# A change to a kernel

A Trainium2 kernel in raw Bass for eight cores. Each change is traced through the code before it is run; then its result is given, and at the end why.

## The inputs

From the reference program:

~~~python
kernel_name = 'mk_sandwich_d1_jaxref_2048_765626'
def setup_inputs(seed: int = 0):
    np.random.seed(seed)
    _w = jnp.asarray
    def _L0_attn_setup():
        import jax, jax.numpy as jnp
        import numpy as np
        D_MODEL = 2048
        N_HEADS = 16
        HEAD_DIM = D_MODEL // N_HEADS
        B, T = (2, 2048)
        key = jax.random.key(seed)
        ks = jax.random.split(key, 9)
        s = 0.02
        x = jax.random.normal(ks[0], (B, T, D_MODEL), dtype=jnp.float32)
        Wq = jax.random.normal(ks[1], (N_HEADS, D_MODEL, HEAD_DIM), dtype=jnp.float32) * s
        bq = jax.random.normal(ks[2], (N_HEADS, HEAD_DIM), dtype=jnp.float32) * s
        Wk = jax.random.normal(ks[3], (N_HEADS, D_MODEL, HEAD_DIM), dtype=jnp.float32) * s
        bk = jax.random.normal(ks[4], (N_HEADS, HEAD_DIM), dtype=jnp.float32) * s
        Wv = jax.random.normal(ks[5], (N_HEADS, D_MODEL, HEAD_DIM), dtype=jnp.float32) * s
        bv = jax.random.normal(ks[6], (N_HEADS, HEAD_DIM), dtype=jnp.float32) * s
        Wo = jax.random.normal(ks[7], (D_MODEL, D_MODEL), dtype=jnp.float32) * s
        bo = jax.random.normal(ks[8], (D_MODEL,), dtype=jnp.float32) * s
        return {'x': x, 'Wq': Wq, 'bq': bq, 'Wk': Wk, 'bk': bk, 'Wv': Wv, 'bv': bv, 'Wo': Wo, 'bo': bo}
    _L0_attn_in = _L0_attn_setup()
    def _L0_ffn_setup():
        import jax, jax.numpy as jnp
        import numpy as np
        EPS = 1e-07
        def per_token_quant_int8(x, eps=EPS):
            absmax = jnp.max(jnp.abs(x), axis=-1, keepdims=True)
            scale = jnp.maximum(absmax, eps) / 127.0
            q = jnp.clip(jnp.round(x / scale), -128, 127).astype(jnp.int8)
            return (q, scale)
        key = jax.random.key(seed)
        k1, k2, k3, k4 = jax.random.split(key, 4)
        B, S, IN, OUT = (4, 4096, 2048, 2048)
        x = jax.random.normal(k1, (B, S, IN), dtype=jnp.float32)
        weight = jax.random.randint(k2, (OUT, IN), -127, 128, dtype=jnp.int32).astype(jnp.int8)
        w_scale = jax.random.uniform(k3, (OUT, 1), dtype=jnp.float32) * 0.01 + 0.0001
        bias = jax.random.normal(k4, (OUT,), dtype=jnp.float32)
        return {'x': x, 'weight': weight, 'w_scale': w_scale, 'bias': bias}
    _L0_ffn_in = _L0_ffn_setup()
    _d = {
        "L0_attn_x": _L0_attn_in["x"],
        "L0_attn_Wq": _L0_attn_in["Wq"],
        "L0_attn_bq": _L0_attn_in["bq"],
        "L0_attn_Wk": _L0_attn_in["Wk"],
        "L0_attn_bk": _L0_attn_in["bk"],
        "L0_attn_Wv": _L0_attn_in["Wv"],
        "L0_attn_bv": _L0_attn_in["bv"],
        "L0_attn_Wo": _L0_attn_in["Wo"],
        "L0_attn_bo": _L0_attn_in["bo"],
        "L0_ffn_weight": _L0_ffn_in["weight"],
        "L0_ffn_w_scale": _L0_ffn_in["w_scale"],
        "L0_ffn_bias": _L0_ffn_in["bias"],
    }
    _x0 = _d["L0_attn_x"]
    _d["L0_attn_x"] = jax.random.normal(jax.random.fold_in(jax.random.key(seed), 1), (4, 4096, 2048), dtype=_x0.dtype)
    del _x0
    return _d
~~~

## The kernel

This version passes the check below. Parts that the changes do not touch are left out, as marked.

~~~python
import contextlib
import numpy as np
import ml_dtypes
import concourse.bass as bass
import concourse.mybir as mybir
from concourse.bass_utils import run_bass_kernel_spmd
F32 = mybir.dt.float32
BF16 = mybir.dt.bfloat16
I8 = mybir.dt.int8
ALU = mybir.AluOpType
AF = mybir.ActivationFunctionType
AX = mybir.AxisListType
LN_EPS = 1e-5
Q_EPS = 1e-7
ROUND = 12582912.0
T, C, H, D = 4096, 2048, 16, 128
NT = T // 128
KC = C // 128
NG = 4
SCALE = float(D) ** -0.5
LAG = 3
END = 10
RP = 16
SB = 10
V2_AT = 10
class Plan:
# ... lines 27 to 31 left out
        self.NQ = sum(n for _, n in queries)
# ... lines 33 to 40 left out
        self.N = len(self.steps)
# ... lines 42 to 55 left out
        self.NB = sum(self.ends)
# ... lines 57 to 80 left out
        last = LAG + 6
# ... lines 82 to 108 left out
        self.kq_end = [1 + self.job_no[("kq", h, self.NJ - 1)] for h in range(H)]
# ... lines 110 to 118 left out
    def bound_due(self, g):
        for h in (g // self.N + 1, g // self.N):
            i = g - (h - 1) * self.N
            if 1 <= h < H and i in self.bound_at:
                return h, self.bound_at[i]
        return None
    def comb_due(self, g):
        for h in (g // self.N, g // self.N - 1):
            i = g - h * self.N
            if 0 <= h < H and i in self.comb_at:
                return h, self.comb_at.index(i)
        return None
    def split_due(self, g):
        for h in (g // self.N, g // self.N - 1):
            i = g - h * self.N
            if 0 <= h < H and i in self.split_at:
                return h, self.split_at.index(i)
        return None
    def copy_due(self, g):
        for h in (g // self.N, g // self.N - 1):
            i = g - h * self.N - LAG
            if self.copies and 0 <= h < H and i in self.first[1:]:
                return h, self.first.index(i) - 1
        return None
    def bounded_before(self, h, j):
        kind = self.jobs[j][0]
        before = [(g, i) for g in (h - 1, h) for i in self.bounds
                  if g >= 0 and self.bounds[i][0] == kind and (g, i) < (h, j)]
        return max(before) if before else None
    def xt(self, t, kc):
        a, n = next((a, n) for a, n in self.chunks if a <= t < a + n)
        return a * 128 * KC + kc * n * 128 + (t - a) * 128
    def frees(self, lo, hi):
        of = [j for j, (kind, c) in enumerate(self.jobs)
              for a, n in [(self.queries if kind == "q" else self.chunks)[c]]
              for x, m in self.chunks if x <= a < x + m
              if x * 128 * KC < hi and (x + m) * 128 * KC > lo]
        return max(of) if of else None
EVEN = [(0, 3), (3, 3), (6, 3), (9, 4), (13, 4), (17, 4)]
PLANS = [
# ... lines 159 to 169 left out
NKM = max(p.NK for p in PLANS)
NQM = max(p.NQ for p in PLANS)
NCM = max(p.NC for p in PLANS)
KQ = max(p.NK + p.NQ for p in PLANS) * 128
SEMS = (["id_in", "const_in", "cst", "wqk0", "wqk1"]
        + ["wv%d%d" % (s, k) for s in range(2) for k in range(4)] + ["bv%d" % g for g in range(NG)]
        + ["x_in%d" % i for i in range(3)]
        + ["bn_a", "ve_a", "sd_a", "rs_a", "nm_a", "ln_a", "tp_mm", "tp_ev"]
        + ["job_mm", "job_ev"] + ["vs%d" % i for i in range(4)] + ["vl0", "vl1"]
        + ["sq_ok", "misc_mm", "misc_rd", "kr_ok", "km_ok", "bt_ok", "pw_ok", "negb_ok"]
        + ["s_mm", "exp_ok", "mask_ok", "pv_mm", "den_mm", "hi_ok", "lo_ok", "rec_ok", "yc_ok", "y_ev"]
        + ["ys%d" % i for i in range(4)]
        + ["wo%d" % i for i in range(4)] + ["w8%d" % i for i in range(4)]
        + ["cw_in", "cf_in", "bo_in", "bo_a", "bo_ok", "yj0", "yj1", "xc0", "xc1", "xc2", "xc3"]
        + ["o_mm", "bn_o", "bn_c", "bn_l", "ag_a", "ag_c", "mv_c", "ve_c", "sd_c", "rs_c", "nm_c",
           "ln2", "x1_ok", "ln3", "am_ok", "sc_ok", "rc_ok", "qt_ok", "qn_ok", "qx0", "qx1",
           "f_mm", "f_ev", "fb_ok", "ln4", "res_ok", "tl_f", "tl_b", "ln5", "tl_ok",
           "out0", "out1", "out2", "out3", "out_l"])
class Seen:
    def __init__(self, eng, sems):
        self.eng, self.sems, self.top = eng, sems, {}
    def wait_ge(self, name, value):
        if value > self.top.get(name, 0):
            self.top[name] = value
            self.eng.wait_ge(self.sems[name], value)
def build_nc():
# ... lines 196 to 198 left out
    def dram(name, shape, dtype, kind=None):
        return (nc.dram_tensor(name, shape, dtype, kind=kind) if kind else
                nc.dram_tensor(name, shape, dtype)).ap()
# ... lines 202 to 210 left out
    wsc_b = dram("wsc_b", [128, C], F32, "ExternalInput")
    fbias_b = dram("fbias_b", [128, C], F32, "ExternalInput")
# ... lines 213 to 217 left out
    with contextlib.ExitStack() as top:
        S = {k: top.enter_context(nc.semaphore(k)) for k in SEMS}
        base = 8448
        area = base + 2 * KC * T
        KB = 1024
        def at(name, shape, dtype, off):
            return nc.alloc_sbuf_tensor_at(name, shape, dtype, offset=off)
        xT = at("xT", [128, KC * T], BF16, base)
        small = area
# ... lines 227 to 229 left out
        ones = at("ones", [128, 128], BF16, small + 768)
        sel2 = at("sel2", [128, 128], BF16, small + 1024)
        sel4 = at("sel4", [128, 128], BF16, small + 1280)
        bqk = at("bqk", [128, 2 * H], F32, small + 1536)
        bn6 = at("bn6", [128, 4, 6], F32, small + 1664)
        mv = at("mv", [128, 2], F32, small + 1760)
        c_ve = at("c_ve", [128, 1], F32, small + 1792)
        c_sd = at("c_sd", [128, 1], F32, small + 1824)
        c_rs = at("c_rs", [128, 4], F32, small + 1856)
        c_nm = at("c_nm", [128, 4], F32, small + 1888)
        kr = at("kr", [128, 2], F32, small + 1920)
        kq4 = at("kq4", [128, 4], F32, small + 1952)
        km1 = at("km1", [128, 1], F32, small + 1984)
# ... lines 243 to 254 left out
        eps = at("eps", [128, 1], F32, small + 2464)
        A = area + 3 * KB
# ... lines 257 to 268 left out
        hi = at("hi", [128, 512], BF16, A + 48 * KB)
        lo = at("lo", [128, 512], BF16, A + 49 * KB)
        P = at("P", [128, RP, 512], BF16, A + 50 * KB)
        rb = at("rb", [128, 512], F32, A + 66 * KB)
        even = PLANS[0].NK * 256
        ysb = [at("ysb%d" % p, [128, 512], F32, A + 8 * KB * p + even) for p in range(2)]
        x1 = [at("x1_0", [128, C], F32, A), at("x1_1", [128, C], F32, A + 8 * KB),
              at("x1_2", [128, C], F32, A + 24 * KB), at("x1_3", [128, C], F32, A + 56 * KB)]
        wrk = at("wrk", [128, C], F32, A + 16 * KB)
        yj = at("yj", [128, 2, H, 128], BF16, A + 32 * KB)
        bohl = at("bohl", [128, C], BF16, A + 40 * KB)
        qn = at("qn", [128, C], BF16, A + 44 * KB)
        fo = at("fo", [128, C], F32, A + 48 * KB)
        qx0 = at("qx0", [128, KC, 128], BF16, A + 64 * KB)
# ... lines 283 to 285 left out
        wsc = at("wsc", [128, C], F32, A + 68 * KB)
        fb = at("fb", [128, C], F32, A + 76 * KB)
        bof = at("bof", [128, C], F32, A + 68 * KB)
        ob = [at("ob0", [128, C], F32, A + 68 * KB), at("ob1", [128, C], F32, A + 76 * KB)]
        bn_o = [at("bno%d" % j, [128, 4, 6], F32, area + 2688 + 96 * j) for j in range(2)]
        bhi = at("bhi", [128, C], BF16, A + 44 * KB)
        with nc.psum_tensor("tp", [128, 4, 1024], BF16) as tp:
            pass
        ps = top.enter_context(nc.psum_tensor("ps", [128, 8, 512], F32))
        S_BANK, Y_BANK, DEN, MISC, JOB = 0, 2, 4, 5, 6
        def xt_cols(pl, t0, n, kc):
            o = pl.xt(t0, kc)
            return xT[:, o:o + n * 128]
        def xt_half(pl, t, u):
            n = (pl.xt(t, 1) - pl.xt(t, 0)) // 128
            o = pl.xt(t, 8 * u)
            first = next(a for a, m in pl.chunks if a <= t < a + m)
            o -= (t - first) * 128
            return xT[:, o:o + 8 * n * 128].rearrange("p (k n) -> p k n", n=n * 128)[
                :, :, (t - first) * 128:(t - first) * 128 + 128]
        def k_cols(pl, h, a, n):
            return kq[h % 2][:, a * 128:(a + n) * 128]
        def q_cols(pl, h, a, n):
            o = (pl.NK + a - pl.q0) * 128
            return kq[h % 2][:, o:o + n * 128]
        def wo_cols(n, kc):
            o = (7 - n) * KC * 512 + kc * 512
            return xT[:, o:o + 512]
        def w8_cols(n, kc):
            o = (3 - n) * KC * 512 + kc * 512
            return xT[:, o:o + 512]
        def qx(pl, j):
            return qx1[j - pl.NQ + 2] if j >= pl.NQ - 2 else qx0
        def ffn(pl, j):
            return fo1 if j == pl.NQ - 2 else fo
        def tile_order(pl):
            order = []
            for j in range(2, pl.NQ):
                order += [("o", j), ("f", j - 2)]
            return order + [("f", pl.NQ - 2), ("f", pl.NQ - 1)]
        def sync_program(sp, pl):
            w = Seen(sp, S)
            NK, NQ, NC, N = pl.NK, pl.NQ, pl.NC, pl.N
            def load_y(j):
                c = next(c for c, (a, m) in enumerate(pl.queries) if j < a - pl.q0 + m)
                if j >= 2:
                    w.wait_ge("o_mm", 4 * (j - 1))
                else:
                    w.wait_ge("s_mm", (H - 1) * N)
                for i in range(4):
                    w.wait_ge("ys%d" % i, 16 * len(range(i, (H - 1) * NC + c + 1, 4)))
                sp.dma_start(out=yj[:, j % 2, :, :], in_=yt_h[j, :, :, :]
                             ).then_inc(S["yj%d" % (j % 2)], 16)
            def load_xc(j):
                if j >= 4:
                    w.wait_ge("out%d" % (j % 4), 16 * (j // 4))
                if j == 0:
                    w.wait_ge("y_ev", H * NC - 1)
                t = pl.q0 + j
                sp.dma_start(out=x1[j % 4][:, :], in_=x_seq[t * 128:(t + 1) * 128, :]
                             ).then_inc(S["xc%d" % (j % 4)], 16)
            def transpose(j):
                w.wait_ge("qn_ok", j + 1)
                if j >= NQ - 2:
                    w.wait_ge("o_mm", 4 * NQ)
                elif j >= 1:
                    w.wait_ge("f_mm", 4 * j)
                else:
                    w.wait_ge("y_ev", H * NC)
                sp.dma_start_transpose(out=qx(pl, j)[:, :, :], in_=qn[:, :]
                                       ).then_inc(S["qx%d" % (j % 2)], 16)
            def load_x(t):
                if t >= 3:
                    w.wait_ge("ln_a", t - 2)
                sp.dma_start(out=xin[:, t % 3, :], in_=x_seq[t * 128:(t + 1) * 128, :]
                             ).then_inc(S["x_in%d" % (t % 3)], 16)
            def store_v(g, t):
                n = pl.v_no[(g, t)]
                w.wait_ge("job_ev", pl.job_no[("v", g, t)] + 1)
                sp.dma_start(out=v_g[g, t * 128:(t + 1) * 128, :], in_=vst[:, n % 4, :]
                             ).then_inc(S["vs%d" % (n % 4)], 16)
            def load_bv(g):
                sp.dma_start(out=bvb[:, g * 512:(g + 1) * 512], in_=bv_b[:, g * 512:(g + 1) * 512]
                             ).then_inc(S["bv%d" % g], 16)
# ... lines 370 to 393 left out
            for h in range(H):
                if h >= 1 and h + 1 < H:
                    load_v(sp, w, pl, h + 1)
                if h == H - 2:
                    w.wait_ge("job_mm", pl.kq_end[H - 2])
                    sp.dma_start(out=bof[0:1, :], in_=bo_row).then_inc(S["bo_in"], 16)
                    sp.dma_start(out=bof[32:33, :], in_=bo_row).then_inc(S["bo_in"], 16)
                for c, (a, m) in enumerate(pl.queries):
                    n = h * pl.NC + c
                    if h == H - 1 and c == NC - 1:
                        load_xc(0)
                        load_y(2)
                    w.wait_ge("y_ev", n + 1)
                    sp.dma_start(
                        out=yt_h[a - pl.q0:a - pl.q0 + m, :, h, :].rearrange("t d q -> d t q"),
                        in_=yT[:, n % 4, 0:m * 128].rearrange("d (t q) -> d t q", q=128)
                        ).then_inc(S["ys%d" % (n % 4)], 16)
                    if h == H - 1 and c == 0:
                        load_y(0)
                        load_y(1)
            w.wait_ge("pv_mm", H * N)
            load_xc(1)
            for i in range(4):
                w.wait_ge("ys%d" % i, 16 * len(range(i, H * NC, 4)))
            load_xc(2)
            w.wait_ge("den_mm", H * pl.NB)
            load_xc(3)
            w.wait_ge("ln2", 1)
            sp.dma_start(out=wsc[:, :], in_=wsc_b).then_inc(S["cw_in"], 16)
            for j in range(1, NQ):
                if j + 2 < NQ:
                    load_y(j + 2)
                transpose(j - 1)
                if j == 1:
                    w.wait_ge("ln2", 2)
                    sp.dma_start(out=fb[:, :], in_=fbias_b).then_inc(S["cf_in"], 16)
                if j == NQ - 1:
                    transpose(j)
                if j >= 2:
                    store_out(sp, w, j - 2)
                if 2 <= j < NQ - 2:
                    load_xc(j + 2)
            store_out(sp, w, NQ - 2)
            for n in range(4):
                w.wait_ge("tl_ok", n + 1)
                sp.dma_start(out=out_t[(NQ - 1) * 128:NQ * 128, n * 512:(n + 1) * 512],
                             in_=x1[(NQ - 1) % 4][:, n * 512:(n + 1) * 512]
# ... lines 441 to 444 left out
        def load_v(sp, w, pl, h):
            g, p = h // 4, h % 2
            last = max(pl.v_no[(g, t)] for t in range(pl.NK))
            for i in range(4):
                w.wait_ge("vs%d" % i, 16 * len(range(i, last + 1, 4)))
            if h < 2:
                w.wait_ge("job_mm", pl.v_end[2])
            else:
                w.wait_ge("pv_mm", (h - 1) * pl.N)
            sp.dma_start(out=v_sb[p][:, 0:pl.NK, :],
                         in_=v_g[g, 0:pl.NK * 128, (h % 4) * 128:(h % 4) * 128 + 128]
                         .rearrange("(t p) d -> p t d", p=128)).then_inc(S["vl%d" % p], 16)
        def store_out(sp, w, j):
            w.wait_ge("res_ok", j + 1)
            sp.dma_start(out=out_t[j * 128:(j + 1) * 128, :], in_=x1[j % 4][:, :]
                         ).then_inc(S["out%d" % (j % 4)], 16)
        def gpsimd_program(g, pl):
            w = Seen(g, S)
            NC, N = pl.NC, pl.N
            def load_wv(grp, k):
                s = grp % 2
                g.dma_start(out=wv[s][:, 4 * k:4 * k + 4, :],
                            in_=wv_p[grp, :, k * 2048:(k + 1) * 2048]
                            ).then_inc(S["wv%d%d" % (s, k)], 16)
            def load_wqk(h):
                p = 0 if h == 0 else (h - 1) % 2
                if h == 1:
                    w.wait_ge("job_mm", pl.kq_end[0])
                if h == 2:
                    w.wait_ge("job_ev", pl.v_end[3])
                    for i in range(4):
                        w.wait_ge("vs%d" % i, 16 * len(range(i, NG * pl.NK, 4)))
                if h >= 3:
                    w.wait_ge("job_mm", pl.kq_end[h - 2])
                g.dma_start(out=wqk[p][:, 0, :, :], in_=wq_p[h, :, :]).then_inc(S["wqk%d" % p], 16)
                g.dma_start(out=wqk[p][:, 1, :, :], in_=wk_p[h, :, :]).then_inc(S["wqk%d" % p], 16)
# ... lines 481 to 557 left out
        def tensor_program(pe, pl):
            w = Seen(pe, S)
            NK, NQ, NJ, NC, N = pl.NK, pl.NQ, pl.NJ, pl.NC, pl.N
            def transposes(t):
                w.wait_ge("ln_a", t + 1)
                for u in (2 * t, 2 * t + 1):
                    if u >= 4:
                        w.wait_ge("tp_ev", u - 3)
                    for k in range(8):
                        kc = (u % 2) * 8 + k
                        mm = pe.transpose(tp[:, u % 4, k * 128:(k + 1) * 128],
                                          xln[:, t % 2, kc * 128:(kc + 1) * 128], ident[:, :])
                    mm.then_inc(S["tp_mm"], 1)
            def open_job(job):
                if job >= 2:
                    w.wait_ge("job_ev", job - 1)
                return JOB + job % 2
            def v_job(grp, t):
                b = open_job(pl.job_no[("v", grp, t)])
                w.wait_ge("tp_ev", 2 * t + 2)
                for kc in range(KC):
                    w.wait_ge("wv%d%d" % (grp % 2, kc // 4), 16 * (grp // 2 + 1))
                    mm = pe.matmul(ps[:, b, :], xt_cols(pl, t, 1, kc), wv[grp % 2][:, kc, :],
                                   start=(kc == 0), stop=(kc == KC - 1))
                mm.then_inc(S["job_mm"], 1)
# ... lines 583 to 596 left out
            def open_misc(*use):
                if pl.misc[use] >= 1:
                    w.wait_ge("misc_rd", pl.misc[use])
# ... lines 600 to 614 left out
            def scores(s):
                h, i = s // N, s % N
                c, v, kt, q0, _ = pl.steps[i]
                a, n = pl.queries[c]
                if v == 0:
                    j = max(pl.job_of[("q", c)], pl.last_k)
                    w.wait_ge("job_ev", pl.job_no[("kq", h, j)] + 1)
                if s >= 2:
                    w.wait_ge("exp_ok", s - 1)
                pe.matmul(ps[:, S_BANK + s % 2, q0 * 128:n * 128], k_cols(pl, h, kt, 1),
                          q_cols(pl, h, a + q0, n - q0), start=True, stop=True
                          ).then_inc(S["s_mm"], 1)
# ... lines 627 to 655 left out
            def combine(h, c):
                sel = sel1 if pl.groups[c] == 1 else sel4
                m = 128 * pl.queries[c][1]
                w.wait_ge("lo_ok", h * NC + c + 1)
                open_misc("comb", h, c)
                pe.matmul(ps[:, MISC, 0:m], sel[:, :], hi[:, 0:m], start=True, stop=False)
                pe.matmul(ps[:, MISC, 0:m], sel[:, :], lo[:, 0:m], start=False, stop=True
                          ).then_inc(S["misc_mm"], 1)
# ... lines 664 to 721 left out
            for kind, j in tile_order(pl):
                if kind == "o":
# ... lines 724 to 726 left out
                    else:
                        w.wait_ge("ln2", j)
                    for n in range(4):
                        if j == 2 and n == 2:
# ... lines 731 to 733 left out
                        for hc in range(H):
                            mm = pe.matmul(ps[:, n, :], yj[:, j % 2, hc, :], wo_cols(n, hc),
                                           start=False, stop=(hc == H - 1))
                        mm.then_inc(S["o_mm"], 1)
                else:
                    w.wait_ge("qx%d" % (j % 2), 16 * (j // 2 + 1))
                    if j == 0:
                        w.wait_ge("lo_ok", H * NC)
                        w.wait_ge("misc_rd", len(pl.misc))
                        w.wait_ge("job_ev", pl.kq_end[H - 1] + 8)
                    if j == NQ - 1:
                        w.wait_ge("ln2", NQ)
                    for n in range(4):
                        w.wait_ge("w8%d" % n, 16)
# ... lines 748 to 752 left out
                                           start=(kc == 0), stop=(kc == KC - 1))
                        mm.then_inc(S["f_mm"], 1)
        def scalar_program(a, pl):
            w = Seen(a, S)
            NK, NQ, NC, N = pl.NK, pl.NQ, pl.NC, pl.N
            for t in range(NK):
                w.wait_ge("ve_a", t + 1)
                if t >= 1:
                    w.wait_ge("rs_a", t)
                a.activation(c_sd[:, :], c_ve[:, :], AF.Sqrt).then_inc(S["sd_a"], 1)
                w.wait_ge("nm_a", t + 1)
                if t >= 2:
                    w.wait_ge("tp_mm", 2 * (t - 1))
                w.wait_ge("x_in%d" % (t % 3), 16 * (t // 3 + 1))
                a.activation(xln[:, t % 2, :], xin[:, t % 3, :], AF.Identity,
                             bias=c_nm[:, t % 4:t % 4 + 1], scale=c_rs[:, t % 4:t % 4 + 1]
                             ).then_inc(S["ln_a"], 1)
                for u in (2 * t, 2 * t + 1):
                    w.wait_ge("tp_mm", u + 1)
                    a.activation(xt_half(pl, t, u % 2),
                                 tp[:, u % 4, :].rearrange("p (k n) -> p k n", n=128), AF.Copy
                                 ).then_inc(S["tp_ev"], 1)
            def copy_values(h, c):
                n, m = h * NC + c, 128 * pl.queries[c][1]
                w.wait_ge("pv_mm", h * N + pl.first[c + 1])
                if n >= 2:
                    w.wait_ge("y_ev", n - 1)
                a.activation(ysb[n % 2][:, 0:m], ps[:, Y_BANK + n % 2, 0:m], AF.Copy
                             ).then_inc(S["yc_ok"], 1)
            for s in range(H * N):
# ... lines 783 to 791 left out
                else:
                    r = s - RP
                    w.wait_ge("pv_mm", r + 1)
                    w.wait_ge("den_mm", (r // N) * pl.NB + pl.batch[r % N] + 1)
                k = (h % 2) * NC + c
                a.activation(P[:, s % RP, q0 * 128:m], ps[:, S_BANK + s % 2, q0 * 128:m],
                             AF.Exp, bias=negb[:, k:k + 1], scale=SCALE).then_inc(S["exp_ok"], 1)
                if pl.copy_due(s):
                    copy_values(*pl.copy_due(s))
            def deviation(i):
                w.wait_ge("ve_c", i + 1)
                if i >= 1:
                    w.wait_ge("rs_c", i)
                a.activation(c_sd[:, :], c_ve[:, :], AF.Sqrt).then_inc(S["sd_c"], 1)
            def quantize(j):
                w.wait_ge("rc_ok", j + 1)
                a.activation(wrk[:, :], wrk[:, :], AF.Identity, bias=rnd[:, :],
                             scale=d_rc[:, j % 2:j % 2 + 1]).then_inc(S["qt_ok"], 1)
            def last_norm(j, i):
                deviation(i)
                w.wait_ge("nm_c", i + 1)
                w.wait_ge("fb_ok", 4 * j + 4)
                a.activation(ffn(pl, j)[:, :], ffn(pl, j)[:, :], AF.Identity,
                             bias=c_nm[:, i % 4:i % 4 + 1],
                             scale=c_rs[:, i % 4:i % 4 + 1]).then_inc(S["ln4"], 1)
            i = 0
            for j in range(NQ + 2):
                if 1 <= j <= NQ:
                    quantize(j - 1)
                if j >= 3:
                    last_norm(j - 3, i)
                    i += 1
                if j < NQ:
                    deviation(i)
                    w.wait_ge("nm_c", i + 1)
                    if j >= 1:
                        w.wait_ge("qn_ok", j)
                    src = ob[j][:, :] if j < 2 else ps[:, 0:4, :].rearrange("p a b -> p (a b)")
                    if j < 2:
                        w.wait_ge("job_ev", pl.kq_end[H - 1] + 4 * j + 4)
                    a.activation(wrk[:, :], src, AF.Identity, bias=c_nm[:, i % 4:i % 4 + 1],
                                 scale=c_rs[:, i % 4:i % 4 + 1]).then_inc(S["ln2"], 1)
                    if j == 0:
                        for s in range(H * N, H * N + LAG + 1):
                            if pl.copy_due(s):
                                copy_values(*pl.copy_due(s))
                    i += 1
                    deviation(i)
                    w.wait_ge("nm_c", i + 1)
                    w.wait_ge("x1_ok", j + 1)
                    a.activation(wrk[:, :], x1[j % 4][:, :], AF.Identity,
                                 bias=c_nm[:, i % 4:i % 4 + 1],
                                 scale=c_rs[:, i % 4:i % 4 + 1]).then_inc(S["ln3"], 1)
                    i += 1
            deviation(i)
            w.wait_ge("nm_c", i + 1)
            for n in range(4):
                w.wait_ge("tl_b", n + 1)
                a.activation(wrk[:, n * 512:(n + 1) * 512], wrk[:, n * 512:(n + 1) * 512],
                             AF.Identity, bias=c_nm[:, i % 4:i % 4 + 1],
                             scale=c_rs[:, i % 4:i % 4 + 1]).then_inc(S["ln5"], 1)
        def vector_program(v, pl):
            w = Seen(v, S)
            NK, NQ, NJ, NC, N = pl.NK, pl.NQ, pl.NJ, pl.NC, pl.N
            v.memset(ones[:, :], 1.0)
            v.memset(sel1[:, :], 0.0)
            v.memset(sel2[:, :], 0.0)
            v.memset(sel4[:, :], 0.0)
            v.memset(half[:, :], 0.5)
            v.memset(rnd[:, :], ROUND)
            v.memset(c127[:, :], 127.0).then_inc(S["bo_a"], 1)
            w.wait_ge("bo_a", 1)
            v.reciprocal(r127[:, :], c127[:, :]).then_inc(S["bo_a"], 1)
            w.wait_ge("bo_a", 2)
            for q in range(4):
                if q < 1:
                    v.memset(sel1[32 * q:32 * q + 1, :], 1.0)
                if q < 2:
                    v.memset(sel2[32 * q:32 * q + 1, :], 1.0)
                last = v.memset(sel4[32 * q:32 * q + 1, :], 1.0)
            last.then_inc(S["cst"], 1)
            stats = {"a": 0, "c": 0}
            def norm_end(parts, i, tag):
                v.bn_aggr(mv[:, :], parts[:, :, :]).then_inc(S["ag_" + tag], 1)
                w.wait_ge("ag_" + tag, i + 1)
                if i >= 1:
                    w.wait_ge("sd_" + tag, i)
                v.tensor_scalar(c_ve[:, :], mv[:, 1:2], LN_EPS, None, ALU.add
                                ).then_inc(S["ve_" + tag], 1)
                w.wait_ge("sd_" + tag, i + 1)
                b = i % 4
                v.reciprocal(c_rs[:, b:b + 1], c_sd[:, :]).then_inc(S["rs_" + tag], 1)
                w.wait_ge("rs_" + tag, i + 1)
                v.tensor_scalar(c_nm[:, b:b + 1], mv[:, 0:1], c_rs[:, b:b + 1], -1.0,
                                ALU.mult, ALU.mult).then_inc(S["nm_" + tag], 1)
            def norm_of(src, i, tag, waits=None):
                for k in range(4):
                    if waits:
                        w.wait_ge(waits[0], waits[1] + k)
                    v.bn_stats(bn6[:, k, :], src[:, k * 512:(k + 1) * 512]
                               ).then_inc(S["bn_" + tag], 1)
                stats[tag] += 4
                w.wait_ge("bn_" + tag, stats[tag])
                norm_end(bn6, i, tag)
            def x_stats(t):
                w.wait_ge("x_in%d" % (t % 3), 16 * (t // 3 + 1))
                if t >= 1:
                    w.wait_ge("nm_a", t)
                if t >= 4:
                    w.wait_ge("ln_a", t - 3)
                norm_of(xin[:, t % 3, :], t, "a")
            def v_out(grp, t):
                n, job = pl.v_no[(grp, t)], pl.job_no[("v", grp, t)]
                w.wait_ge("job_mm", job + 1)
                w.wait_ge("bv%d" % grp, 16)
                if n >= 4:
                    w.wait_ge("vs%d" % (n % 4), 16 * (n // 4))
                v.tensor_tensor(vst[:, n % 4, :], ps[:, JOB + job % 2, :],
                                bvb[:, grp * 512:(grp + 1) * 512], ALU.add
                                ).then_inc(S["job_ev"], 1)
            def kq_out(h, j):
                kind, c = pl.jobs[j]
# ... lines 914 to 922 left out
                v.tensor_scalar(dst, ps[:, JOB + job % 2, 0:n * 128], bqk[:, b:b + 1], None,
                                ALU.add).then_inc(S["job_ev"], 1)
                w.wait_ge("job_ev", job + 1)
                if pl.bounded_before(h, j):
                    w.wait_ge("misc_mm", pl.misc[("bound",) + pl.bounded_before(h, j)] + 1)
                v.tensor_tensor(src, dst, dst, ALU.mult).then_inc(S["sq_ok"], 1)
            def bound_max(h, j):
                kind, i = pl.bounds[j]
# ... lines 931 to 960 left out
            def mask(s):
                h, i = s // N, s % N
                _, _, _, q0, masked = pl.steps[i]
                if not masked:
                    return
                w.wait_ge("exp_ok", s + 1)
                blk = P[:, s % RP, q0 * 128:q0 * 128 + 128]
                v.tensor_tensor(blk, blk, tri[:, :], ALU.mult).then_inc(S["mask_ok"], 1)
            def split_sums(h, c):
                n, r, m = h * NC + c, 32 * pl.groups[c], 128 * pl.queries[c][1]
                w.wait_ge("den_mm", h * pl.NB + pl.batch[pl.first[c + 1] - 1] + 1)
                if n >= 1:
                    w.wait_ge("misc_mm", pl.misc[("comb", (n - 1) // NC, (n - 1) % NC)] + 1)
                v.tensor_copy(hi[0:r, 0:m], ps[0:r, DEN, 0:m]).then_inc(S["hi_ok"], 1)
                w.wait_ge("hi_ok", n + 1)
                v.tensor_tensor(lo[0:r, 0:m], ps[0:r, DEN, 0:m], hi[0:r, 0:m], ALU.subtract
                                ).then_inc(S["lo_ok"], 1)
            def invert(h, c, part):
                n, m = h * NC + c, 128 * pl.queries[c][1]
                use = pl.misc[("comb", h, c)]
                if part == 0:
                    w.wait_ge("misc_mm", use + 1)
                    if n >= 1:
                        w.wait_ge("y_ev", n)
                    v.reciprocal(rb[:, 0:m // 2], ps[:, MISC, 0:m // 2]).then_inc(S["rec_ok"], 1)
                    return
                v.reciprocal(rb[:, m // 2:m], ps[:, MISC, m // 2:m]).then_inc(S["misc_rd"], 1)
                w.wait_ge("rec_ok", n + 1)
                w.wait_ge("misc_rd", use + 1)
                if n >= 4:
                    w.wait_ge("ys%d" % (n % 4), 16 * (n // 4))
                if pl.copies:
                    w.wait_ge("yc_ok", n + 1)
                    v.tensor_tensor(yT[:, n % 4, 0:m], ysb[n % 2][:, 0:m], rb[:, 0:m], ALU.mult
                                    ).then_inc(S["y_ev"], 1)
                    return
                w.wait_ge("pv_mm", h * N + pl.first[c + 1])
                v.tensor_tensor(yT[:, n % 4, 0:m], ps[:, Y_BANK + n % 2, 0:m], rb[:, 0:m], ALU.mult
                                ).then_inc(S["y_ev"], 1)
            def o_out(jj):
                j, n = jj // 4, jj % 4
                job = pl.kq_end[H - 1] + jj
                src = ps[:, JOB + job % 2, :]
                w.wait_ge("o_mm", jj + 1)
                w.wait_ge("bo_ok", 1)
                v.bn_stats(bn_o[j][:, n, :], src).then_inc(S["bn_o"], 1)
                v.tensor_copy(ob[j][:, n * 512:(n + 1) * 512], src).then_inc(S["job_ev"], 1)
# ... lines 1008 to 1052 left out
            def quant_scale(j):
                w.wait_ge("ln3", j + 1)
                v.tensor_reduce(d_am[:, :], wrk[:, :], AX.X, ALU.max, apply_absolute_value=True
                                ).then_inc(S["am_ok"], 1)
                w.wait_ge("am_ok", j + 1)
                v.tensor_scalar(insc[:, j:j + 1], d_am[:, :], Q_EPS, r127[:, :], ALU.max,
                                ALU.mult).then_inc(S["sc_ok"], 1)
                w.wait_ge("sc_ok", j + 1)
                v.reciprocal(d_rc[:, j % 2:j % 2 + 1], insc[:, j:j + 1]).then_inc(S["rc_ok"], 1)
            def quant_out(j):
                w.wait_ge("qt_ok", j + 1)
                if j >= 1:
                    w.wait_ge("qx%d" % ((j - 1) % 2), 16 * ((j - 1) // 2 + 1))
                else:
                    w.wait_ge("bo_ok", 1)
                v.tensor_scalar(qn[:, :], wrk[:, :], ROUND, None, ALU.subtract
                                ).then_inc(S["qn_ok"], 1)
            def f_out(j, n):
                w.wait_ge("f_mm", 4 * j + n + 1)
                if n == 0:
                    w.wait_ge("cw_in", 16)
                    if 1 <= j < NQ - 2:
                        w.wait_ge("res_ok", j)
                v.scalar_tensor_tensor(ffn(pl, j)[:, n * 512:(n + 1) * 512], ps[:, 4 + n, :],
                                       insc[:, j:j + 1], wsc[:, n * 512:(n + 1) * 512],
                                       ALU.mult, ALU.mult).then_inc(S["f_ev"], 1)
            def first_residual(j):
                w.wait_ge("ln2", j + 1)
                w.wait_ge("xc%d" % (j % 4), 16 * (j // 4 + 1))
                v.tensor_tensor(x1[j % 4][:, :], wrk[:, :], x1[j % 4][:, :], ALU.add
                                ).then_inc(S["x1_ok"], 1)
            def second_norm(j, i):
                w.wait_ge("x1_ok", j + 1)
                w.wait_ge("nm_c", i)
                norm_of(x1[j % 4][:, :], i, "c")
            def last_norm(j, i):
                w.wait_ge("nm_c", i)
                norm_of(ffn(pl, j)[:, :], i, "c", ("fb_ok", 4 * j + 1))
            def last_residual(j):
                w.wait_ge("ln4", j + 1)
                v.tensor_tensor(x1[j % 4][:, :], ffn(pl, j)[:, :], x1[j % 4][:, :], ALU.add
                                ).then_inc(S["res_ok"], 1)
            def tail_part(n):
                part = wrk[:, n * 512:(n + 1) * 512]
                w.wait_ge("f_mm", 4 * NQ - 3 + n)
                v.scalar_tensor_tensor(part, ps[:, n, :], insc[:, NQ - 1:NQ],
                                       wsc[:, n * 512:(n + 1) * 512], ALU.mult, ALU.mult
                                       ).then_inc(S["tl_f"], 1)
                w.wait_ge("cf_in", 16)
                w.wait_ge("tl_f", n + 1)
                v.tensor_tensor(part, part, fb[:, n * 512:(n + 1) * 512], ALU.add
                                ).then_inc(S["tl_b"], 1)
                w.wait_ge("tl_b", n + 1)
                v.bn_stats(bn_o[0][:, n, :], part).then_inc(S["bn_l"], 1)
            last = (H - 1, NC - 1)
            w.wait_ge("bn_o", 4)
            norm_end(bn_o[0], 0, "c")
            o_out(4)
            split_sums(*last)
            o_out(5)
            first_residual(0)
            o_out(6)
            second_norm(0, 1)
            o_out(7)
            quant_scale(0)
            invert(*last, 0)
            quant_out(0)
            invert(*last, 1)
            w.wait_ge("y_ev", H * NC)
            w.wait_ge("exp_ok", H * N)
            w.wait_ge("pv_mm", H * N)
            w.wait_ge("den_mm", H * pl.NB)
            w.wait_ge("misc_mm", len(pl.misc))
            w.wait_ge("bn_o", 8)
            norm_end(bn_o[1], 2, "c")
            first_residual(1)
            second_norm(1, 3)
            quant_scale(1)
            i = 4
            for j in range(2, NQ):
                quant_out(j - 1)
                if j >= 3:
                    last_norm(j - 3, i)
                    last_residual(j - 3)
                    i += 1
                w.wait_ge("nm_c", i)
                norm_of(ps[:, 0:4, :].rearrange("p a b -> p (a b)"), i, "c", ("o_mm", 4 * j + 1))
                f_out(j - 2, 0)
                first_residual(j)
                f_out(j - 2, 1)
                second_norm(j, i + 1)
                f_out(j - 2, 2)
                f_out(j - 2, 3)
                quant_scale(j)
                i += 2
            quant_out(NQ - 1)
            last_norm(NQ - 3, i)
            f_out(NQ - 2, 0)
            f_out(NQ - 2, 1)
            last_residual(NQ - 3)
            f_out(NQ - 2, 2)
            f_out(NQ - 2, 3)
            last_norm(NQ - 2, i + 1)
            tail_part(0)
            last_residual(NQ - 2)
            for n in range(1, 4):
                tail_part(n)
            i += 2
            w.wait_ge("bn_l", 4)
            w.wait_ge("nm_c", i)
            norm_end(bn_o[0], i, "c")
            for n in range(4):
                x = x1[(NQ - 1) % 4][:, n * 512:(n + 1) * 512]
                w.wait_ge("ln5", n + 1)
                v.tensor_tensor(x, wrk[:, n * 512:(n + 1) * 512], x, ALU.add
                                ).then_inc(S["tl_ok"], 1)
        def sync(sp):
            even = sp.value_load(place) == 0
            with sp.If(even):
                sync_program(sp, PLANS[0])
            with sp.Else():
                sync_program(sp, PLANS[1])
        def gpsimd(g):
            even = g.value_load(place) == 0
            with g.If(even):
                gpsimd_program(g, PLANS[0])
            with g.Else():
                gpsimd_program(g, PLANS[1])
        def tensor(pe):
            even = pe.value_load(place) == 0
            with pe.If(even):
                tensor_program(pe, PLANS[0])
            with pe.Else():
                tensor_program(pe, PLANS[1])
        def scalar(a):
            even = a.value_load(place) == 0
            with a.If(even):
                scalar_program(a, PLANS[0])
            with a.Else():
                scalar_program(a, PLANS[1])
        def vector(v):
            even = v.value_load(place) == 0
            with v.If(even):
                vector_program(v, PLANS[0])
            with v.Else():
                vector_program(v, PLANS[1])
# ... lines 1199 to 1205 left out
def make_in_maps(x, Wq, bq, Wk, bk, Wv, bv, Wo, bo, w8, w_scale, fbias):
    bf = ml_dtypes.bfloat16
    B = x.shape[0]
    def per_head(w):
        return np.ascontiguousarray(
            w.reshape(H, KC, 128, D).transpose(0, 2, 1, 3).reshape(H, 128, C))
    def per_group(w):
        return np.ascontiguousarray(
            w.reshape(KC, 128, 4, 512).transpose(2, 1, 0, 3).reshape(4, 128, KC * 512))
# ... lines 1215 to 1221 left out
    wsc_b = np.ascontiguousarray(np.broadcast_to(w_scale.reshape(1, C), (128, C)))
# ... lines 1223 to 1226 left out
    for core in range(2 * B):
# ... lines 1228 to 1238 left out
def assemble_out(results, B):
    out = np.empty((B, T, C), np.float32)
    for core in range(2 * B):
        b, h = divmod(core, 2)
        pl = PLANS[h]
        o = np.asarray(results[core]["out"])
        for j in range(pl.NQ):
            t = pl.tiles[pl.q0 + j]
            out[b, t * 128:(t + 1) * 128, :] = o[j * 128:(j + 1) * 128, :]
    return out
_NC_CACHE = {}
def kernel(L0_attn_x, L0_attn_Wq, L0_attn_bq, L0_attn_Wk, L0_attn_bk,
# ... lines 1251 to 1253 left out
    B = x.shape[0]
# ... lines 1255 to 1267 left out
~~~

## The check

Each version is built for the chip and then run in the instruction-level simulator with its race detector on. The run must end, and the outputs must be finite and agree with the reference within bounds. A version can fail by a data race, a semaphore race, a deadlock, NaN or inf, wrong values, a read of memory that it has not written, or a refusal by the build. The simulator fills memory that was never written with NaN and refuses most reads of bytes that still belong to an earlier tile. The race detector takes semaphore waits and drains, with what follows from them, as order. Queue order serves between TensorE's matmuls and transposes, except in the row-tile case below; on another engine it does not order a compute instruction's write after an earlier compute instruction's read, whatever the distance. It also counts as data races, when nothing orders them, two engines on one PSUM bank and 32-partition quadrant, reads included; two matmuls from different row tiles of one tiling mode into one bank and quadrant; and two Pool instructions in which different Q7 cores both read or both write the same 16 partitions, the cores being counted from each operand's start partition. A wait on an engine's compute instruction covers its earlier compute instructions. Most reads of SBUF or PSUM bytes last written under another tensor's name are refused, padding included.

## Change 1, to the kernel above

~~~diff
--- before.py
+++ after.py
@@ -174,14 +174,14 @@
 SEMS = (["id_in", "const_in", "cst", "wqk0", "wqk1"]
         + ["wv%d%d" % (s, k) for s in range(2) for k in range(4)] + ["bv%d" % g for g in range(NG)]
         + ["x_in%d" % i for i in range(3)]
-        + ["bn_a", "ve_a", "sd_a", "rs_a", "nm_a", "ln_a", "tp_mm", "tp_ev"]
+        + ["bn_a", "sd_a", "rs_a", "nm_a", "ln_a", "tp_mm", "tp_ev"]
         + ["job_mm", "job_ev"] + ["vs%d" % i for i in range(4)] + ["vl0", "vl1"]
         + ["sq_ok", "misc_mm", "misc_rd", "kr_ok", "km_ok", "bt_ok", "pw_ok", "negb_ok"]
         + ["s_mm", "exp_ok", "mask_ok", "pv_mm", "den_mm", "hi_ok", "lo_ok", "rec_ok", "yc_ok", "y_ev"]
         + ["ys%d" % i for i in range(4)]
         + ["wo%d" % i for i in range(4)] + ["w8%d" % i for i in range(4)]
         + ["cw_in", "cf_in", "bo_in", "bo_a", "bo_ok", "yj0", "yj1", "xc0", "xc1", "xc2", "xc3"]
-        + ["o_mm", "bn_o", "bn_c", "bn_l", "ag_a", "ag_c", "mv_c", "ve_c", "sd_c", "rs_c", "nm_c",
+        + ["o_mm", "bn_o", "bn_c", "bn_l", "ag_a", "ag_c", "sd_c", "rs_c", "nm_c",
            "ln2", "x1_ok", "ln3", "am_ok", "sc_ok", "rc_ok", "qt_ok", "qn_ok", "qx0", "qx1",
            "f_mm", "f_ev", "fb_ok", "ln4", "res_ok", "tl_f", "tl_b", "ln5", "tl_ok",
            "out0", "out1", "out2", "out3", "out_l"])
@@ -233,7 +233,6 @@
         bqk = at("bqk", [128, 2 * H], F32, small + 1536)
         bn6 = at("bn6", [128, 4, 6], F32, small + 1664)
         mv = at("mv", [128, 2], F32, small + 1760)
-        c_ve = at("c_ve", [128, 1], F32, small + 1792)
         c_sd = at("c_sd", [128, 1], F32, small + 1824)
         c_rs = at("c_rs", [128, 4], F32, small + 1856)
         c_nm = at("c_nm", [128, 4], F32, small + 1888)
@@ -272,8 +271,8 @@
         rb = at("rb", [128, 512], F32, A + 66 * KB)
         even = PLANS[0].NK * 256
         ysb = [at("ysb%d" % p, [128, 512], F32, A + 8 * KB * p + even) for p in range(2)]
-        x1 = [at("x1_0", [128, C], F32, A), at("x1_1", [128, C], F32, A + 8 * KB),
-              at("x1_2", [128, C], F32, A + 24 * KB), at("x1_3", [128, C], F32, A + 56 * KB)]
+        x1 = [at("x1_0", [128, C], F32, A), at("x1_1", [128, C], F32, A + 56 * KB),
+              at("x1_2", [128, C], F32, A + 24 * KB), at("x1_3", [128, C], F32, A + 8 * KB)]
         wrk = at("wrk", [128, C], F32, A + 16 * KB)
         yj = at("yj", [128, 2, H, 128], BF16, A + 32 * KB)
         bohl = at("bohl", [128, C], BF16, A + 40 * KB)
@@ -403,6 +402,11 @@
                     if h == H - 1 and c == NC - 1:
                         load_xc(0)
                         load_y(2)
+                        w.wait_ge("pv_mm", H * N)
+                        w.wait_ge("den_mm", H * pl.NB)
+                        load_xc(1)
+                        w.wait_ge("ln2", 1)
+                        sp.dma_start(out=wsc[:, :], in_=wsc_b).then_inc(S["cw_in"], 16)
                     w.wait_ge("y_ev", n + 1)
                     sp.dma_start(
                         out=yt_h[a - pl.q0:a - pl.q0 + m, :, h, :].rearrange("t d q -> d t q"),
@@ -411,27 +415,22 @@
                     if h == H - 1 and c == 0:
                         load_y(0)
                         load_y(1)
-            w.wait_ge("pv_mm", H * N)
-            load_xc(1)
+            transpose(0)
             for i in range(4):
                 w.wait_ge("ys%d" % i, 16 * len(range(i, H * NC, 4)))
             load_xc(2)
-            w.wait_ge("den_mm", H * pl.NB)
+            load_y(3)
+            w.wait_ge("ln2", 2)
+            sp.dma_start(out=fb[:, :], in_=fbias_b).then_inc(S["cf_in"], 16)
             load_xc(3)
-            w.wait_ge("ln2", 1)
-            sp.dma_start(out=wsc[:, :], in_=wsc_b).then_inc(S["cw_in"], 16)
-            for j in range(1, NQ):
+            for j in range(2, NQ):
                 if j + 2 < NQ:
                     load_y(j + 2)
                 transpose(j - 1)
-                if j == 1:
-                    w.wait_ge("ln2", 2)
-                    sp.dma_start(out=fb[:, :], in_=fbias_b).then_inc(S["cf_in"], 16)
                 if j == NQ - 1:
                     transpose(j)
-                if j >= 2:
-                    store_out(sp, w, j - 2)
-                if 2 <= j < NQ - 2:
+                store_out(sp, w, j - 2)
+                if j + 2 < NQ:
                     load_xc(j + 2)
             store_out(sp, w, NQ - 2)
             for n in range(4):
@@ -756,10 +755,10 @@
             w = Seen(a, S)
             NK, NQ, NC, N = pl.NK, pl.NQ, pl.NC, pl.N
             for t in range(NK):
-                w.wait_ge("ve_a", t + 1)
+                w.wait_ge("ag_a", t + 1)
                 if t >= 1:
                     w.wait_ge("rs_a", t)
-                a.activation(c_sd[:, :], c_ve[:, :], AF.Sqrt).then_inc(S["sd_a"], 1)
+                a.activation(c_sd[:, :], mv[:, 1:2], AF.Sqrt, bias=eps[:, :]).then_inc(S["sd_a"], 1)
                 w.wait_ge("nm_a", t + 1)
                 if t >= 2:
                     w.wait_ge("tp_mm", 2 * (t - 1))
@@ -799,10 +798,10 @@
                 if pl.copy_due(s):
                     copy_values(*pl.copy_due(s))
             def deviation(i):
-                w.wait_ge("ve_c", i + 1)
+                w.wait_ge("ag_c", i + 1)
                 if i >= 1:
                     w.wait_ge("rs_c", i)
-                a.activation(c_sd[:, :], c_ve[:, :], AF.Sqrt).then_inc(S["sd_c"], 1)
+                a.activation(c_sd[:, :], mv[:, 1:2], AF.Sqrt, bias=eps[:, :]).then_inc(S["sd_c"], 1)
             def quantize(j):
                 w.wait_ge("rc_ok", j + 1)
                 a.activation(wrk[:, :], wrk[:, :], AF.Identity, bias=rnd[:, :],
@@ -815,34 +814,33 @@
                              bias=c_nm[:, i % 4:i % 4 + 1],
                              scale=c_rs[:, i % 4:i % 4 + 1]).then_inc(S["ln4"], 1)
             i = 0
-            for j in range(NQ + 2):
-                if 1 <= j <= NQ:
-                    quantize(j - 1)
-                if j >= 3:
-                    last_norm(j - 3, i)
+            for j in range(NQ):
+                deviation(i)
+                w.wait_ge("nm_c", i + 1)
+                if j >= 1:
+                    w.wait_ge("qn_ok", j)
+                src = ob[j][:, :] if j < 2 else ps[:, 0:4, :].rearrange("p a b -> p (a b)")
+                if j < 2:
+                    w.wait_ge("job_ev", pl.kq_end[H - 1] + 4 * j + 4)
+                a.activation(wrk[:, :], src, AF.Identity, bias=c_nm[:, i % 4:i % 4 + 1],
+                             scale=c_rs[:, i % 4:i % 4 + 1]).then_inc(S["ln2"], 1)
+                if j == 0:
+                    for s in range(H * N, H * N + LAG + 1):
+                        if pl.copy_due(s):
+                            copy_values(*pl.copy_due(s))
+                deviation(i + 1)
+                w.wait_ge("nm_c", i + 2)
+                w.wait_ge("x1_ok", j + 1)
+                a.activation(wrk[:, :], x1[j % 4][:, :], AF.Identity,
+                             bias=c_nm[:, (i + 1) % 4:(i + 1) % 4 + 1],
+                             scale=c_rs[:, (i + 1) % 4:(i + 1) % 4 + 1]).then_inc(S["ln3"], 1)
+                quantize(j)
+                i += 2
+                if j >= 2:
+                    last_norm(j - 2, i)
                     i += 1
-                if j < NQ:
-                    deviation(i)
-                    w.wait_ge("nm_c", i + 1)
-                    if j >= 1:
-                        w.wait_ge("qn_ok", j)
-                    src = ob[j][:, :] if j < 2 else ps[:, 0:4, :].rearrange("p a b -> p (a b)")
-                    if j < 2:
-                        w.wait_ge("job_ev", pl.kq_end[H - 1] + 4 * j + 4)
-                    a.activation(wrk[:, :], src, AF.Identity, bias=c_nm[:, i % 4:i % 4 + 1],
-                                 scale=c_rs[:, i % 4:i % 4 + 1]).then_inc(S["ln2"], 1)
-                    if j == 0:
-                        for s in range(H * N, H * N + LAG + 1):
-                            if pl.copy_due(s):
-                                copy_values(*pl.copy_due(s))
-                    i += 1
-                    deviation(i)
-                    w.wait_ge("nm_c", i + 1)
-                    w.wait_ge("x1_ok", j + 1)
-                    a.activation(wrk[:, :], x1[j % 4][:, :], AF.Identity,
-                                 bias=c_nm[:, i % 4:i % 4 + 1],
-                                 scale=c_rs[:, i % 4:i % 4 + 1]).then_inc(S["ln3"], 1)
-                    i += 1
+            last_norm(NQ - 2, i)
+            i += 1
             deviation(i)
             w.wait_ge("nm_c", i + 1)
             for n in range(4):
@@ -859,6 +857,7 @@
             v.memset(sel4[:, :], 0.0)
             v.memset(half[:, :], 0.5)
             v.memset(rnd[:, :], ROUND)
+            v.memset(eps[:, :], LN_EPS)
             v.memset(c127[:, :], 127.0).then_inc(S["bo_a"], 1)
             w.wait_ge("bo_a", 1)
             v.reciprocal(r127[:, :], c127[:, :]).then_inc(S["bo_a"], 1)
@@ -872,12 +871,9 @@
             last.then_inc(S["cst"], 1)
             stats = {"a": 0, "c": 0}
             def norm_end(parts, i, tag):
-                v.bn_aggr(mv[:, :], parts[:, :, :]).then_inc(S["ag_" + tag], 1)
-                w.wait_ge("ag_" + tag, i + 1)
                 if i >= 1:
                     w.wait_ge("sd_" + tag, i)
-                v.tensor_scalar(c_ve[:, :], mv[:, 1:2], LN_EPS, None, ALU.add
-                                ).then_inc(S["ve_" + tag], 1)
+                v.bn_aggr(mv[:, :], parts[:, :, :]).then_inc(S["ag_" + tag], 1)
                 w.wait_ge("sd_" + tag, i + 1)
                 b = i % 4
                 v.reciprocal(c_rs[:, b:b + 1], c_sd[:, :]).then_inc(S["rs_" + tag], 1)
@@ -1114,10 +1110,10 @@
             o_out(6)
             second_norm(0, 1)
             o_out(7)
+            invert(*last, 0)
             quant_scale(0)
-            invert(*last, 0)
+            invert(*last, 1)
             quant_out(0)
-            invert(*last, 1)
             w.wait_ge("y_ev", H * NC)
             w.wait_ge("exp_ok", H * N)
             w.wait_ge("pv_mm", H * N)
@@ -1130,34 +1126,29 @@
             quant_scale(1)
             i = 4
             for j in range(2, NQ):
-                quant_out(j - 1)
-                if j >= 3:
-                    last_norm(j - 3, i)
-                    last_residual(j - 3)
-                    i += 1
                 w.wait_ge("nm_c", i)
                 norm_of(ps[:, 0:4, :].rearrange("p a b -> p (a b)"), i, "c", ("o_mm", 4 * j + 1))
+                if j == 2:
+                    quant_out(1)
+                first_residual(j)
                 f_out(j - 2, 0)
-                first_residual(j)
+                second_norm(j, i + 1)
                 f_out(j - 2, 1)
-                second_norm(j, i + 1)
                 f_out(j - 2, 2)
+                quant_scale(j)
                 f_out(j - 2, 3)
-                quant_scale(j)
-                i += 2
-            quant_out(NQ - 1)
-            last_norm(NQ - 3, i)
-            f_out(NQ - 2, 0)
-            f_out(NQ - 2, 1)
-            last_residual(NQ - 3)
-            f_out(NQ - 2, 2)
-            f_out(NQ - 2, 3)
-            last_norm(NQ - 2, i + 1)
+                last_norm(j - 2, i + 2)
+                quant_out(j)
+                last_residual(j - 2)
+                i += 3
+            for n in range(4):
+                f_out(NQ - 2, n)
+            last_norm(NQ - 2, i)
             tail_part(0)
             last_residual(NQ - 2)
             for n in range(1, 4):
                 tail_part(n)
-            i += 2
+            i += 1
             w.wait_ge("bn_l", 4)
             w.wait_ge("nm_c", i)
             norm_end(bn_o[0], i, "c")
~~~

### Trace

1. Hunks in order.
 - `SEMS` loses `ve_a`, `ve_c`, `mv_c`.
 - The tensor `c_ve` (small + 1792) goes.
 - `x1_1` moves to A+56K and `x1_3` to A+8K.
 - Sync at `h == H-1, c == NC-1` gains waits on `pv_mm`, `den_mm`, `load_xc(1)`, a wait on `ln2` 1 and the `wsc` load.
 - The sync tail issues `transpose(0)`, `load_xc(2)`, `load_y(3)`, `fb`, `load_xc(3)`, then a loop from 2.
 - ScalarE's two Sqrt sites read `mv[:, 1:2]` with `bias=eps`.
 - ScalarE's loop becomes ln2, ln3, quantize, last_norm(j-2).
 - VectorE adds the `eps` memset, and `norm_end` drops two instructions or waits.
 - The last `invert` parts and `quant_out(0)` are reordered.
 - VectorE's loop and tail are reordered and the norm indices change.

2. Who writes `eps` before its first read? `v.memset(eps[:, :], LN_EPS)` runs at VectorE's start. ScalarE's first Sqrt waits `ag_a` 1, incremented by a later VectorE instruction, so the memset is covered. The operand is a [128,1] fp32 bias in SBUF. The Trainium skill's ScalarE page gives `func(scale * in + bias)`, so the result is sqrt(var + 1e-5), the old arithmetic. Its neighbours at small+2464 are partly left out; it was already allocated there.

3. Does `mv` lose an ordering? The new `bn_aggr` overwrites what ScalarE's Sqrt i-1 reads; `w.wait_ge("sd_" + tag, i)` now stands before it. VectorE's own read of `mv[:, 0:1]` at i-1 needs `nm`.
 - `x_stats` waits `nm_a` t.
 - `second_norm`, `last_norm` and the loop's norm wait `nm_c` i.
 - Index 2 has no explicit wait, but `quant_scale(0)` waited `ln3` 1, and ScalarE had waited `nm_c` 2 before it.
 - At c index 0, `sd_a` NK was waited, and the last `nm_a` reaches VectorE through `ln_a`, the transposes, `tp_ev` and the jobs.
 All closed.

4. The removed `ag` wait also ordered bn_aggr's write against the `c_nm` read, and its read of `bn6` against the next bn_stats. `w.wait_ge("sd_" + tag, i + 1)` follows, and Sqrt i waited `ag` i+1, so both follow transitively. `c_sd` is rewritten only after `rs` i. Closed.

5. Do the norm indices agree? VectorE: 0, 1 for tile 0; 2, 3 for tile 1; at j=2 they are 4, 5 and `last_norm(0, 6)`; at j=3, 7, 8, 9. ScalarE: j=0 uses 0, 1; j=1 uses 2, 3; j=2 uses 4, 5, then i becomes 6 for `last_norm(0, 6)`, then 7. After the loop both have 4+3(NQ-2) for `last_norm(NQ-2)` and one more for the tail. `c_rs` slot i%4 is overwritten after `sd` i+1, which follows the ScalarE reads of i-1 and earlier. Equal.

6. Can the new sync block hang? At c=NC-1 the last store is held behind `pv_mm` H*N, `den_mm` H*NB and `ln2` 1. The first two need only earlier loads. `ln2(0)` needs o_out 0..3 and `norm_end(bn_o[0], 0)`, hence `load_y(0)`, issued at c=0. VectorE's last `invert` part 1 waits the `ys` of n-4, already issued, and `yc_ok` H*NC, which ScalarE gives after `ln2(0)`. Nothing there waits for the last store. The bodies of `o_matmul`, `values` and `sums` are left out in part. No printed line closes a cycle.

7. Is A+56K..64K free for `load_xc(1)`? `P` spans 50K..66K, so 56K..64K is inside it. Its readers are the pv and den matmuls, both waited for in full; the exp and mask writes precede those. `hi`/`lo` (48K..50K), `fo` (48K..56K), `qx0` (64K..68K) and `rb` (66K..68K) are disjoint. Closed.

8. Is A+8K..16K free for `x1_3`? `ysb1` sits at A+8K+even. H*NC-1 is odd, so the last values use `ysb1`, read by the product that makes `y_ev` H*NC. `load_xc(3)` comes after the last store's wait on that value. `x1_0` overlays `ysb0`, whose last reader gives `y_ev` H*NC-1, still waited in `load_xc(0)`.

9. The early `wsc` load covers 68K..76K, the same bytes as `ob0` and `bof`. `ob0` had been written over the whole range and was last read by `ln2(0)`; the `ln2` 1 wait closes this. `fb` over `ob1` waits `ln2` 2.

10. First trips of the tail. VectorE does `invert(last,0)`, `quant_scale(0)` (needs `ln3` 1), `invert(last,1)`, `quant_out(0)` (needs `qt_ok` 1). ScalarE now runs `quantize(0)` directly after ln3(0), needing only `rc_ok` 1. `transpose(0)` waits `qn_ok` 1 and `y_ev` H*NC, so `rb` and `P` are dead under `qx0`. `load_y(3)` waits `o_mm` 8, freeing yj slot 1.

11. VectorE j=2: the norm needs `o_mm` 9..12 and `sd_c` 5. ScalarE gives sd 5, then waits `nm_c` 5 and `qn_ok` 2; `quant_out(1)` follows the norm and only needs `qt_ok` 2, already obtainable. Its qx wait is on transpose 0. Then `ln2` 3 releases `first_residual(2)`. f_out(0, n) needs f tile 0, which follows o tile 2 on TensorE and needs `qx0`. Quantize(2) precedes ScalarE's Sqrt 6, and VectorE gave `rc_ok` 3 before `last_norm(0, 6)`. Progress.

12. Middle trip, j=5: `quant_out(5)` waits transpose 4. Sync trip 5 first does `load_y(7)`, needing `o_mm` 24, tiles 0..5, already met by VectorE's norm; transpose 4 needs `qn_ok` 5 and `f_mm` 16, tile 3, consumed in the same VectorE trip before `quant_out(5)`. `load_xc(7)` then waits out3 16, stored in the same sync trip. No cycle. f_out(3,0) waits `res_ok` 3, given at VectorE trip 4, so `fo` is free.

13. `wrk`: ln2(j) waits `qn_ok` j; ln3(j) waits `x1_ok` j+1; quantize(j) waits `rc_ok` j+1. `last_norm` touches only fo or fo1. `tail_part(0)` writes `wrk` after `f_mm` 4NQ-3, which needs transpose NQ-1 and so `qn_ok` NQ. Ordered.

14. Last trip: `quant_out(NQ-1)` precedes `last_residual(NQ-3)`; sync issues transpose NQ-2, then NQ-1, before waiting for `res_ok` NQ-2. fo1's uses come later than before, and its address is left out. gpsimd's bias adds feed `fb_ok`; their body is left out, while the printed consumers keep tile order.

15. PSUM: o tile j+1 waits `ln2` j+1 before banks 0..3, after both the bn_stats and the ScalarE read. f_out keeps its `f_mm` waits on banks 4..7. The first f tile still waits `lo_ok`, `misc_rd` and `job_ev`.

16. No fault is found. The riskiest new access is the `x1_1` load over `P` before the last values are stored, closed by `w.wait_ge("den_mm", H * pl.NB)` with `pv_mm`. Some doubt remains for the left-out gpsimd and address lines. The forecast is a pass.

Verdict before the run: it passes the check (chance of passing: 87 in 100).

### Result

The version passed the check. It also gave the right result on a Trainium2 chip.

## Why change 1 passed

A near version failed with a data race:

~~~text
RaceCondition: Single-core race (core 0)
WRITE(ysb1_92) without proper synchronization with prior op WRITE(x1_1_94) that updates xc1 to 16, but this WRITE only waited on xc1 >= 0. The prior op is SDMA packets on HWDGE queue of SP (qSPDynamicHW) engines 0,1,2,3,4,5,6,7,8,9,10,11,12,13,14,15 (#229 on engine 0).
Prior Instruction I-588 :  SP DMACopy out=[dt.float32@x1_1_94_set:[[2048, 128], [1, 2048]]] in=[dt.float32@x_seq_set+262144:[[2048, 128], [1, 2048]]] queue=qSPDynamicHW mode=Copy oob_is_err=True cce_op=AluOpType.bypass single_packet=False ant_dge_precooked=True  update:S[xc1]+=16
[cut]
~~~

From that version to this one:

~~~diff
--- before.py
+++ after.py
@@ -272,6 +272,6 @@
         even = PLANS[0].NK * 256
         ysb = [at("ysb%d" % p, [128, 512], F32, A + 8 * KB * p + even) for p in range(2)]
-        x1 = [at("x1_0", [128, C], F32, A), at("x1_1", [128, C], F32, A + 8 * KB),
-              at("x1_2", [128, C], F32, A + 24 * KB), at("x1_3", [128, C], F32, A + 56 * KB)]
+        x1 = [at("x1_0", [128, C], F32, A), at("x1_1", [128, C], F32, A + 56 * KB),
+              at("x1_2", [128, C], F32, A + 24 * KB), at("x1_3", [128, C], F32, A + 8 * KB)]
         wrk = at("wrk", [128, C], F32, A + 16 * KB)
         yj = at("yj", [128, 2, H, 128], BF16, A + 32 * KB)
@@ -404,4 +404,5 @@
                         load_y(2)
                         w.wait_ge("pv_mm", H * N)
+                        w.wait_ge("den_mm", H * pl.NB)
                         load_xc(1)
                         w.wait_ge("ln2", 1)
@@ -422,5 +423,4 @@
             w.wait_ge("ln2", 2)
             sp.dma_start(out=fb[:, :], in_=fbias_b).then_inc(S["cf_in"], 16)
-            w.wait_ge("den_mm", H * pl.NB)
             load_xc(3)
             for j in range(2, NQ):
~~~

The early `load_xc(1)` is where this could most easily have broken. It now runs before sync's `w.wait_ge("y_ev", n + 1)` for the last store. ScalarE may still have the last value copy to do: `copy_values` for n = H*NC-1 stands after `ln2` of tile 0 when it falls past the score loop. With H = 16 that n is odd, so it writes `ysb1`, placed at A + 8 KB + `even`.

The near version kept `x1_1` at A + 8 KB and issued its load after `pv_mm` H*N and the `y_ev` H*NC-1 of `load_xc(0)`, neither of which covers the last copy. Its message names the pair: WRITE(ysb1_92) against WRITE(x1_1_94) by the SP DMA that raises `xc1`, with `xc1` waited only to 0. The instruction that writes `ysb1` is likely that copy; the message's tail is cut.

Here `at("x1_1", [128, C], F32, A + 56 * KB)` keeps the early load clear of `ysb1`. The new bytes lie in `P`, whose matmul readers are covered by `pv_mm` H*N and the moved `w.wait_ge("den_mm", H * pl.NB)`. `x1_3` takes A + 8 KB, loaded after `y_ev` H*NC, by when the last product has read `ysb1`. The old order had the same cover for `x1_1`.

The rule is the check's: a DMA's access and a compute engine's that overlap, at least one of them a write, need order by waits or drains, with what follows from them, whatever the tensor names.

The trace in hindsight. The forecast was right. Step 8 decided it, with step 7: step 8 places the last copy in `ysb1` and puts the A + 8 KB load behind `y_ev` H*NC, the very overlap the near version hit; step 7 clears the new place in `P`. Recounted: `P` is 16 KB, 50K to 66K, so 56K to 64K lies inside; trip 5 needs `o_mm` 24, `f_mm` 16 and `out3` 16. The pass settles the doubts left in steps 6, 14 and 16 about the unprinted matmul bodies, the gpsimd bias adds and the `fo1` address, for the simulator; the separate chip run gave the right result.

To carry over. When a load into a reused SBUF region is moved ahead of a semaphore wait, list every buffer overlapping those bytes with its last writer and reader, including a copy another engine issues late, and check that the remaining waits cover each.
